# A change to a kernel

A Trainium2 kernel in raw Bass. Each change is traced through the code before it is run; then its result is given, and at the end why.

## The inputs

From the reference program:

~~~python
kernel_name = 'mk_xattn_ffn_d2_seqx_r4_1ce000'
~~~

The reference program's inputs, by name, type and shape:

~~~text
x: float32 [16, 128, 256]
ctx_1024: float32 [16, 128, 256]
L0_xattn_igate_kernel: float32 [768, 4]
L0_xattn_igate_bias: float32 [4]
L0_xattn_fgate_kernel: float32 [768, 4]
L0_xattn_fgate_bias: float32 [4]
L0_xattn_outnorm_scale: float32 [256]
L0_ffn_w_gate: float32 [768, 256]
L0_ffn_w_up: float32 [768, 256]
L0_ffn_w_down: float32 [256, 768]
L1_xattn_w_q: float32 [256, 256]
L1_xattn_b_q: float32 [256]
L1_xattn_w_k: float32 [256, 256]
L1_xattn_b_k: float32 [256]
L1_xattn_w_v: float32 [256, 256]
L1_xattn_b_v: float32 [256]
L1_xattn_w_o: float32 [256, 256]
L1_xattn_b_o: float32 [256]
L1_ffn_w_router: float32 [256, 8]
L1_ffn_wi: float32 [8, 256, 1024]
L1_ffn_wo: float32 [8, 1024, 256]
~~~

## The kernel

This version passes the check below. Parts that the changes do not touch are left out, as marked.

~~~python
from contextlib import ExitStack
import numpy as np
import concourse.bass as bass
from concourse import mybir
F32 = mybir.dt.float32
BF16 = mybir.dt.bfloat16
I32 = mybir.dt.int32
U32 = mybir.dt.uint32
I16 = mybir.dt.int16
U16 = mybir.dt.uint16
ALU = mybir.AluOpType
ACT = mybir.ActivationFunctionType
AX = mybir.AxisListType
P = 128
# ... lines 15 to 17 left out
WIDE = 64
# ... lines 19 to 31 left out
    last = first + 2 * turns if turns else first
# ... lines 33 to 59 left out
def build(nc, A, out):
    x_d = A["x"].rearrange("b s d -> s b d")
    ctx_d = A["ctx_1024"].rearrange("b s d -> s b d")
    NB, S, D = A["x"].shape
    KD = D // P
    NH0 = A["L0_xattn_igate_bias"].shape[0]
    DH0 = D // NH0
    FF = A["L0_ffn_w_gate"].shape[0]
    FT = FF // P
    DH1, NH1 = 16, D // 16
    NE = A["L1_ffn_w_router"].shape[1]
    NF = A["L1_ffn_wi"].shape[2]
    NFT = NF // P
    NG, CAP, TOPK = 2, 160, 2
    TG = NB // NG
    ROWS = NG * CAP
    SPARE = CAP - P
    SELW = P + NG * SPARE
# ... lines 78 to 81 left out
    with ctx:
        def sb(name, shape, dt=F32):
            return ctx.enter_context(nc.sbuf_tensor(name, shape, dt))
        def sem(name):
            return ctx.enter_context(nc.semaphore(name))
        RW = D + NE
        xr_d = nc.dram_tensor("token_rows", (NB * S, RW), F32, kind="Internal").ap()
        out_rows = out.rearrange("b s d -> (b s) d")
        ident = sb("ident", [P, P])
# ... lines 91 to 95 left out
        ids = sb("ids", [P, 2 * NB + WIDE], BF16)
# ... lines 97 to 105 left out
        wrt_f = sb("wrt", [P, KD * NE + P])
        wrt = wrt_f[:, 0:KD * NE].rearrange("p (k e) -> p k e", k=KD)
        F3 = sb("F3", [P, 3072])
        T = F3[:, 0:512].rearrange("p (u d) -> p u d", u=2)
        XCT = F3[:, 512:1536].rearrange("p (u k n) -> p u k n", u=2, k=4)
# ... lines 111 to 118 left out
        XIT = sb("XIT", [P, KD * NB * S])
        KT = sb("KT", [P, KD, NB * S])
# ... lines 121 to 124 left out
        def view(o, *shape):
            n = int(np.prod(shape))
            names = "abcd"[:len(shape)]
            ap = arena[:, o:o + n]
            if len(shape) == 1:
                return ap
            kw = {names[k]: shape[k] for k in range(1, len(shape))}
            return ap.rearrange(f"p ({' '.join(names)}) -> p {' '.join(names)}", **kw)
# ... lines 133 to 144 left out
        WN = view(HALF + 4096, 3, 1536)
        LN = view(HALF + 4096 + 4608, 4, KD, D)
# ... lines 147 to 160 left out
        PR = view(0, 2, NH1, P)
        PT = view(4096, 2, NH1, P)
        KM = view(8192, 2, KD, 2, P)
        AO = view(9728, 2, D)
        AT = view(10240, 2, KD, P)
        OS = view(10752, 2, 4, P)
        HT = view(0, 2, NFT, ROWS)
        XE = view(5120, 2, 3, RW)
# ... lines 169 to 174 stand in the diff
        WO = view(20480, 2, NFT, D)
        wgate = view(11568, 6, BLK)
        late_b = view(11824, P // 2).bitcast(BF16)
        ident_b = view(11888, P // 2).bitcast(BF16)
        ST = sb("ST", [P, NB * NH0, 6])
        mean = sb("mean", [P, NB * NH0])
        rstd = sb("rstd", [P, NB * NH0])
        s1 = sb("s1", [P, NB * NH0])
        s2 = sb("s2", [P, NB * NH0])
# ... lines 184 to 216 left out
        place = XIT[:, 1536:1664].rearrange("p (g e t) -> p g e t", g=NG, e=NE)
        segm = XIT[:, 1792:2048]
        LW = XIT[:, 2240:2368].rearrange("p (b e) -> p b e", b=NB)
        cidx_f = XIT[:, 2592:2592 + NG * SELW].rearrange("p (g c) -> p g c", g=NG)
        digits = XIT[:, 3072:3456].bitcast(BF16).rearrange("p (u c) -> p u c", u=2)
        ids_f = XIT[:, 2560:2560 + 2 * NB].rearrange("p (b c) -> p b c", b=NB)
        pA = ctx.enter_context(nc.psum_tensor("pA", [P, 4, 512], F32))
        pB = ctx.enter_context(nc.psum_tensor("pB", [P, 2, 512], F32))
        pC = ctx.enter_context(nc.psum_tensor("pC", [P, 2, 512], F32))
        ps = [pA[:, i, :] for i in range(4)] + [pB[:, i, :] for i in range(2)] + [pC[:, i, :] for i in range(2)]
# ... lines 227 to 234 left out
        def chain(eng, name):
            count = [0]
            def link(ins):
                count[0] += 1
                ins.then_inc(s[name], 1)
                eng.wait_ge(s[name], count[0])
            return link
        XQ = 4
# ... lines 243 to 248 stand in the diff
        GATE_DVE = (0, 1, 2, 4, 5, 8, 11, 12)
        ORDER = (0, 1, 10, 2, 3, 4, 11, 12, 13, 14, 5, 6, 15, 7, 8, 9)
        OWN = (0, 1, 11, 15)
# ... lines 252 to 264 left out
        def places(part):
            return slice({"A": 0, "B": P, "F": 0}[part], {"A": P, "B": ROWS, "F": ROWS}[part])
        BANK_OF = (1, 1, 0, 0)
# ... lines 268 to 274 left out
        def _(sp):
            def bcast(dst, src):
                sp.dma_start(dst, src.partition_broadcast(P)).then_inc(s["small_in"], 16)
            def late(dst, src):
                sp.dma_start(dst, src.partition_broadcast(P)).then_inc(s["late_in"], 16)
            def quarter(dst, src, q, name):
                sp.dma_start(dst[:, 4 * q:4 * q + 4, :], src[:, 4 * q:4 * q + 4, :]).then_inc(s[name], 16)
# ... lines 282 to 286 left out
            sp.dma_start(gk[:, :, 0:NH0], A["L0_xattn_igate_kernel"].rearrange("(k p) h -> p k h", p=P)).then_inc(s["small_in"], 16)
            sp.dma_start(gk[:, :, NH0:2 * NH0], A["L0_xattn_fgate_kernel"].rearrange("(k p) h -> p k h", p=P)).then_inc(s["small_in"], 16)
# ... lines 289 to 292 left out
            sp.dma_start(WN[:, 0, :].rearrange("p (t d) -> p t d", t=FT), A["L0_ffn_w_up"].rearrange("(t p) d -> p t d", p=P)).then_inc(s["wbig_in"], 16)
            sp.dma_start(WN[:, 1, :].rearrange("p (t d) -> p t d", t=FT), A["L0_ffn_w_gate"].rearrange("(t p) d -> p t d", p=P)).then_inc(s["wbig_in"], 16)
            sp.dma_start(WN[:, 2, :].rearrange("p (t d) -> p t d", t=KD), A["L0_ffn_w_down"].rearrange("(t p) d -> p t d", p=P)).then_inc(s["wbig_in"], 16)
            for n, nme in ((1, "k"), (2, "v"), (0, "q")):
                sp.dma_start(LN[:, n], A[f"L1_xattn_w_{nme}"].rearrange("(k p) d -> p k d", p=P)).then_inc(s[f"w{nme}_in"], 16)
            for k in range(KD):
                for e in range(2):
                    sp.dma_start(LN[:, 3, k, :].rearrange("p (j e x) -> p j e x", j=4, e=2)[:, :, e],
                                 A["L1_xattn_w_o"].rearrange("(k p) (e j x) -> k p e j x", p=P, e=2, j=4)[k, :, e]).then_inc(s["wo_in"], 16)
# ... lines 302 to 325 left out
            def normed_out(q):
                if q < 3:
                    sp.wait_ge(s["xr_ready"], q + 2)
                if q >= 1:
                    sp.wait_ge(s["xr_act"], (0, 2, 4, 8)[q])
                sp.dma_start(xr[:, 4 * q:4 * q + 4, 0:D], XR[:, 4 * q:4 * q + 4, 0:D]).then_inc(s[f"xr_out{q // 2}"], 16)
            def probs_out(g):
                sp.wait_ge(s["probs"], g + 1)
                sp.dma_start(xr[:, g * TG:(g + 1) * TG, D:], LG[:, g * TG:(g + 1) * TG, :]).then_inc(s[f"xr_out{g}"], 16)
# ... lines 335 to 341 left out
            sp.wait_ge(s["rows_out"], 16 * 3 * NE)
            sp.wait_ge(s["x3_out"], 16 * XQ)
        @block.gpsimd
        def _(pool):
# ... lines 346 to 373 left out
                pool.wait_ge(s["w_rounded"], b + 1)
                nc.gpsimd.tensor_tensor(W_b(b), W_b(b), S_b(wsc, b).unsqueeze(2).broadcast_to([P, WB, BLK]), ALU.mult).then_inc(s["w_q"], 1)
            flat(NB, [(w_times, 0), (w_scale, 1)])
# ... lines 377 to 384 stand in the diff
            def split_keys(b, u, h):
                if isinstance(b, int) and b == 0:
                    pool.wait_ge(s["oi_ready"], NB)
                    pool.wait_ge(s["k_kept"], 8)
                free_after(pool, s["scores"], b)
                for r in range(2):
                    last = nc.gpsimd.tensor_tensor(KM[:, u, :, r, :], KT[:, :, cols(b, P)], par[:, r:r + 1].unsqueeze(2).broadcast_to([P, KD, P]), ALU.mult)
                last.then_inc(s["km_ready"], 1)
            def add_bo(b, u, h):
                pool.wait_ge(s["xn3"], b + 1)
                nc.gpsimd.tensor_tensor(at(X, b), at(X, b), bo[:, :], ALU.add).then_inc(s["bo_added"], 1)
# ... lines 396 to 409 left out
            pool.wait_ge(s["xr_ready"], 4)
# ... lines 411 to 420 left out
            def rows_in(i):
                e, part = PASSES[i]
                pool.wait_ge(s["token_ready"], i + 1)
                if part == "F":
                    pool.wait_ge(s["xe_tr"], i - 1)
                    pool.wait_ge(s["gcol_ready"], i - 1)
                for c in sorted(CHUNKS[part]):
                    indirect(e, c, xr_d[0:TG * S, :] if part == "A" else xr_d, XE[:, e % 2], True, (TG if part == "A" else NB) * S).then_inc(s[arrived(i)[0]], 16)
# ... lines 429 to 434 left out
            def sums_out(i):
                e, part = PASSES[i]
                for n, c in enumerate(CHUNKS[part]):
                    pool.wait_ge(s["y_ready"], PIECES[i] + n + 1)
# ... lines 439 to 447 stand in the diff
            rows_in(3)
            for i in range(1, len(PASSES)):
                if 4 <= i < len(PASSES) - 1:
                    rows_in(i + 1)
                sums_in(i)
                if i == 2:
                    rows_in(4)
                sums_out(i)
        @block.scalar
        def _(act):
            link = chain(act, "act_chain")
            def rsqrt(k, n, lo=0):
                act.wait_ge(s["ln_var"], k + 1)
                link(nc.scalar.activation(lnv[:, lo:lo + n], var[:, lo:lo + n], ACT.Ln))
                nc.scalar.activation(yv[:, lo:lo + n], lnv[:, lo:lo + n], ACT.Exp, scale=-0.5).then_inc(s["ln_y"], 1)
# ... lines 463 to 466 left out
            def copy_v(b):
                act.wait_ge(s[f"c_in{b // 4}"], 16)
                nc.scalar.activation(VU[:, b, :, 0:DH0], CX[:, b, :].rearrange("p (h d) -> p h d", h=NH0), ACT.Copy).then_inc(s["v_copied"], 1)
            def xt_keep(p):
                act.wait_ge(s["tx_done"], p + 1)
                nc.scalar.activation(XITv[:, :, 2 * p * P:(2 * p + 2) * P], ps[p % 2][:, :].rearrange("p (k n) -> p k n", k=KD), ACT.Copy, scale=0.125).then_inc(s["xt_ready"], 1)
            def ct_keep(p):
                act.wait_ge(s["tc_done"], p + 1)
                nc.scalar.activation(KT[:, :, 2 * p * P:(2 * p + 2) * P], ps[2 + p % 2][:, :].rearrange("p (k n) -> p k n", k=KD), ACT.Copy).then_inc(s["ct_ready"], 1)
# ... lines 476 to 486 left out
            def first_weights_copy(i):
                n = W_ORDER[i]
                act.wait_ge(s["wtr_done"], i + 1)
                nc.scalar.activation(wT[n - 9], ps[2 + i % 2][:, :].rearrange("p (k c) -> p k c", k=2), ACT.Copy).then_inc(s["wtr_copied"], 1)
# ... lines 491 to 501 left out
            def copy_u(b, u, h):
                act.wait_ge(s["av_done"], b + 1)
                nc.scalar.activation(at(HU, b), pC[:, u, 0:NH0 * (DH0 + 1)].rearrange("p (h d) -> p h d", h=NH0), ACT.Copy).then_inc(s["u_copied"], 1)
# ... lines 505 to 508 left out
                for b in (2 * t - 2, 2 * t - 1):
                    if b >= 0:
                        copy_u(b, b % 2, 0)
# ... lines 512 to 518 stand in the diff
                act.wait_ge(s["v_done"], 2 * c + 2)
                for e in range(KD):
                    nc.scalar.activation(KT[:, e, 512 * c:512 * c + 512], (pA, pB)[c % 2][:, e, :], ACT.Identity, bias=bk[:, e:e + 1]).then_inc(s["k_kept"], 1)
            def weights_copy(i):
# ... lines 523 to 526 left out
                nc.scalar.activation(dst, ps[2 + i % 2][:, :].rearrange("p (k c) -> p k c", k=2), ACT.Copy).then_inc(s["wtr_copied"], 1)
            act.wait_ge(s["late_in"], 16 * 6)
            for b in range(NB):
                head_norm(b)
                if b == 2:
                    rsqrt(3, HB * NH0, HB * NH0)
                if b == 3:
# ... lines 534 to 541 stand in the diff
                act.wait_ge(s["tr3_done"], b + 1)
                nc.scalar.activation(XITv[:, :, b * P:(b + 1) * P], ps[b % 2][:, 0:2 * P].rearrange("p (k n) -> p k n", k=2), ACT.Copy).then_inc(s["xit_ready"], 1)
            for b in range(NB):
# ... lines 545 to 547 left out
            def evacuate(dst, name, c, f):
                act.wait_ge(s[f"{name}_done"], c * FT + f + 1)
                nc.scalar.activation(dst[:, f, cols(c, 512)], ps[2 + f][:, :], ACT.Copy).then_inc(s[f"{name}_out"], 1)
# ... lines 551 to 558 left out
            def g_to_int(b):
                if b >= 4:
                    act.wait_ge(s["gs_done"], b - 3)
                nc.scalar.activation(GI[:, b % 4], F_b(G, b), ACT.Copy, scale=sc[:, 7:8]).then_inc(s["g_int_act"], 1)
# ... lines 563 to 571 left out
            def sig_round(b):
# ... lines 573 to 575 left out
                nc.scalar.activation(SI[:, b % 2], SG[:, b % 2], ACT.Copy, scale=65536.0).then_inc(s["sig_int"], 1)
# ... lines 577 to 611 left out
            def o_late(n):
# ... lines 613 to 615 left out
                nc.scalar.activation(OI[:, :, :], F_b(U, LATE[n]), ACT.Copy, scale=sc[:, 13:14]).then_inc(s["o_int"], 1)
# ... lines 617 to 623 left out
            def xt_copy(p):
# ... lines 625 to 628 left out
                nc.scalar.activation(XC4[c % 2][:, :, (p % 2) * 2 * P:(p % 2 + 1) * 2 * P], ps[TURN_BANK[p]][:, :].rearrange("p (k n) -> p k n", k=KD), ACT.Copy).then_inc(s["c_xt"], 1)
# ... lines 630 to 651 left out
            def os_copy(b, u):
                act.wait_ge(s["pv_done"], b + 1)
                free_after(act, s["o_tr"], b)
                nc.scalar.activation(OS[:, u], ps[5 if b < NB - 1 else 0][:, :].rearrange("p (t n) -> p t n", t=4), ACT.Copy).then_inc(s["os_ready"], 1)
            def pt_copy(b, u, g):
# ... lines 657 to 659 left out
                bank = pC[:, BANK_OF[g], :] if b < NB - 1 else ps[g][:, :]
                nc.scalar.activation(PT[:, u, 4 * g:4 * g + 4, :], bank.rearrange("p (k n) -> p k n", k=4), ACT.Copy).then_inc(s["pt_ready"], 1)
            def at_copy(b, u):
                act.wait_ge(s["a_tr"], b + 1)
                free_after(act, s["o_done"], b)
                nc.scalar.activation(AT[:, u], ps[OUT_BANK[b]][:, 0:2 * P].rearrange("p (k n) -> p k n", k=2), ACT.Copy).then_inc(s["at_ready"], 1)
            def xt4(p):
                act.wait_ge(s["d_tr"], p + 1)
# ... lines 668 to 679 stand in the diff
            xt_copy(4)
            xt_copy(5)
            q_out(1, 0)
            q_out(1, 1)
            rsqrt(7, 4, 12)
# ... lines 685 to 723 left out
            act.wait_ge(s["xr_ready"], 1)
# ... lines 725 to 727 left out
            xt4(0)
            xt4(1)
            at_copy(NB - 1, u)
# ... lines 731 to 747 stand in the diff
                e, part = PASSES[i]
                u = e % 2
                act.wait_ge(s["xe_tr"], i + 1)
# ... lines 751 to 757 stand in the diff
                    last = nc.scalar.activation(XET[:, u, k, n], ps[k][:, 0:n.stop - n.start], ACT.Copy)
                last.then_inc(s["xet_ready"], 1)
            def relu(i):
                e, part = PASSES[i]
                if part == "F":
                    act.wait_ge(s["ec_done"], PIECES[i - 1])
                n = places(part)
                for f in range(NFT):
                    act.wait_ge(s["h_done"], i * NFT + f + 1)
                    nc.scalar.activation(HT[:, e % 2, f, n], ps[2 + f % 2][:, 0:n.stop - n.start], ACT.Relu).then_inc(s["h_relu"], 1)
            for i in range(len(PASSES)):
                xet(i)
                relu(i)
        @block.vector
        def _(dve):
# ... lines 773 to 786 left out
            def variance(n, factor=None, lo=0):
                r = slice(lo, lo + n)
                if factor is None:
                    V_.tensor_tensor(var[:, r], s3[:, r], lnv[:, r], ALU.add).then_inc(s["ln_var"], 1)
                else:
# ... lines 792 to 794 left out
                    V_.tensor_scalar(var[:, r], s1[:, r], EPS, None, ALU.add).then_inc(s["ln_var"], 1)
# ... lines 796 to 799 left out
            def inverse_roots(k, n, factor=None, lo=0):
                r = slice(lo, lo + n)
                dve.wait_ge(s["ln_y"], k + 1)
                link(V_.tensor_tensor(s1[:, r], yv[:, r], yv[:, r], ALU.mult))
                link(V_.tensor_tensor(s1[:, r], s1[:, r], var[:, r], ALU.mult))
                link(V_.tensor_scalar(s1[:, r], s1[:, r], -0.5, 1.5, ALU.mult, ALU.add))
                link(V_.tensor_tensor(rstd[:, r], s1[:, r], yv[:, r], ALU.mult))
                if factor is not None:
                    link(V_.tensor_tensor(rstd[:, r], rstd[:, r], factor, ALU.mult))
# ... lines 809 to 882 left out
            V_.tensor_tensor_scan(mT[:, :], zT[:, :], aT[:, :], -3e38, ALU.add, ALU.max).then_inc(s["fgate_dve"], 1)
# ... lines 884 to 887 left out
            V_.tensor_tensor(nmx[:, :, :], cs, AG[:, :, 0:NH0], ALU.add).then_inc(s["fgate_dve"], 1)
# ... lines 889 to 894 left out
            def w_round(b):
                dve.wait_ge(s["w_in_steps"], b + 1)
                V_.tensor_scalar(W_b(b), W_b(b), ROUND, -ROUND, ALU.add, ALU.add).then_inc(s["w_rounded"], 1)
            def weigh(b, u, h):
# ... lines 899 to 901 left out
                V_.scalar_tensor_tensor(out=HC[:, u].rearrange("p (r k) n -> p r (k n)", r=2), in0=HD[:, u].rearrange("p (r k) n -> p r (k n)", r=2),
                                        scalar=1.0, in1=(pB, pA)[u][:, 0:2, 0:2 * P], op0=ALU.min, op1=ALU.mult).then_inc(s["c_ready"], 1)
# ... lines 904 to 910 left out
            def denominators(h):
                if h == 0:
                    dve.wait_ge(s["fgate_act"], 2)
                rows = slice(h * HB, (h + 1) * HB)
# ... lines 915 to 920 left out
            def head_scale(h):
                inverse_roots(2 + h, HB * NH0, den[:, 1, half[h]], h * HB * NH0)
                V_.scalar_tensor_tensor(out=s2[:, half[h]], in0=mean[:, half[h]], scalar=-1.0, in1=rstd[:, half[h]], op0=ALU.mult, op1=ALU.mult).then_inc(s["head_stat"], 1)
            for t in range(NB // 2 + 1):
# ... lines 925 to 927 left out
                if t == 0:
                    w_steps()
# ... lines 930 to 940 stand in the diff
                if t == 5:
                    denominators(0)
                if t == 6:
                    sums(HB * NH0)
            def values_kept(c):
                for i in range(2):
                    dve.wait_ge(s["v_done"], 2 * c + i + 1)
                    V_.tensor_tensor(V[:, 4 * c + 2 * i:4 * c + 2 * i + 2, :, 0:DH1], pC[:, i, :].rearrange("p (b h d) -> p b h d", b=2, h=NH1),
                                     bv[:, :].rearrange("p (h d) -> p h d", h=NH1).unsqueeze(1).broadcast_to([P, 2, NH1, DH1]), ALU.add).then_inc(s["v_kept"], 1)
# ... lines 950 to 952 left out
            values_kept(0)
            head_scale(1)
            def last_head(b, u, h):
                V_.tensor_scalar(at(HU, b)[:, NH0 - 1, 0:DH0], at(HU, b)[:, NH0 - 1, 0:DH0], mean[:, cols(b * NH0 + NH0 - 1, 1)], rstd[:, cols(b * NH0 + NH0 - 1, 1)], ALU.subtract, ALU.mult).then_inc(s["last_normed"], 1)
            def add_heads(b, u, h):
                dve.wait_ge(s["h_scaled"], b + 1)
                V_.tensor_tensor(at(X, b).rearrange("p (h d) -> p h d", h=NH0), at(X, b).rearrange("p (h d) -> p h d", h=NH0), at(HN, b), ALU.add).then_inc(s["x1_ready"], 1)
            def stats2(b, u, h):
# ... lines 961 to 974 stand in the diff
                dve.wait_ge(s["gmT"], k + 1)
                V_.tensor_reduce(gr[0:1, 0:n], ps[5 if k == 3 else 0][0:1, 0:n * P].rearrange("p (c n) -> p c n", c=n), AX.X, ALU.max).then_inc(s["gr_ready"], 1)
# ... lines 977 to 994 left out
            def x_int(c):
                part = XITv[:, :, cols(c, 512)]
                V_.tensor_scalar(part, part, sc[:, 1:2], ROUND, ALU.mult, ALU.add).then_inc(s["offset"], 1)
                dve.wait_ge(s["offset"], c + 1)
                V_.tensor_scalar(part, part, -ROUND, QMAX, ALU.add, ALU.min).then_inc(s["xi_ready"], 1)
# ... lines 1000 to 1143 left out
                V_.tensor_tensor(at(X, b), ps[OUT_BANK[b]][:, 2 * P:4 * P], at(X, b), ALU.add).then_inc(s["x3_ready"], 1)
# ... lines 1145 to 1147 left out
            def attn_out(b, u):
# ... lines 1149 to 1152 left out
                V_.tensor_tensor(AO[:, u, :].rearrange("p (h d) -> p h d", h=NH1), o[:, :, 0:DH1], rs[:, u, :].unsqueeze(2).broadcast_to([P, NH1, DH1]), ALU.mult).then_inc(s["ao_ready"], 1)
# ... lines 1154 to 1157 left out
            def less_max(b, u):
                dve.wait_ge(s["rm_ready"], b + 1)
                for e in range(2):
# ... lines 1161 to 1163 left out
                    V_.tensor_tensor(PR[:, u, part], sco[:, part], rm[:, u, part].unsqueeze(2).broadcast_to([P, part.stop - part.start, P]), ALU.add).then_inc(s["s_sub"], 1)
            def norm4(p):
                normed(XR[:, 2 * p, 0:D], 2 * p)
                normed(XR[:, 2 * p + 1, 0:D], 2 * p + 1).then_inc(s["xr_ready"], 1)
# ... lines 1168 to 1200 left out
            stats4(NB - 1)
            dve.wait_ge(s["row_stats"], 3 * NB)
            variances(4, D, None, 12)
# ... lines 1204 to 1222 stand in the diff
                return ap.unsqueeze(2).broadcast_to([P, TG, NE])
            def largest(g):
                link(V_.tensor_reduce(r1[:, rows(g)], LW[:, rows(g), :], AX.X, ALU.max))
            def less_largest(g):
                V_.tensor_tensor(LG[:, rows(g), :], LW[:, rows(g), :], per_e(r1[:, rows(g)]), ALU.subtract).then_inc(s["lg_sub"], 1)
            def choose(g, k):
                link(V_.tensor_tensor(q1[:, rows(g), :], LW[:, rows(g), :], per_e(r1[:, rows(g)]), ALU.is_equal))
                link(V_.tensor_tensor(q1[:, rows(g), :], q1[:, rows(g), :], rank8[:, rows(g), :], ALU.mult))
                link(V_.tensor_reduce(r1[:, rows(g)], q1[:, rows(g), :], AX.X, ALU.max))
                return V_.tensor_tensor(OH[:, k, g].rearrange("p t e -> p e t"), q1[:, rows(g), :].rearrange("p t e -> p e t"),
                                        per_e(r1[:, rows(g)]).rearrange("p t e -> p e t"), ALU.is_equal)
            def chosen_off(g):
                link(V_.scalar_tensor_tensor(out=LW[:, rows(g), :], in0=OH[:, 0, g], scalar=-3e38, in1=LW[:, rows(g), :], op0=ALU.mult, op1=ALU.add))
            def second(g):
                largest(g)
                choose(g, 1).then_inc(s["oh_ready"], 1)
            NC = TOPK * TG * NE
            def tile_sums(g):
                dve.wait_ge(s["oh_ready"], 2 * g + 1)
                V_.tensor_tensor_scan(cum[:, g * NC:(g + 1) * NC], segm[:, g * NC:(g + 1) * NC], OHs[:, g * NC:(g + 1) * NC], 0.0, ALU.mult, ALU.add).then_inc(s["oh_ready"], 1)
            def probabilities(g):
                dve.wait_ge(s["lg_exp"], g + 1)
                link(V_.tensor_reduce(r1[:, rows(g)], LG[:, rows(g), :], AX.X, ALU.add))
                link(V_.reciprocal(r1[:, rows(g)], r1[:, rows(g)]))
                V_.tensor_tensor(LG[:, rows(g), :], LG[:, rows(g), :], per_e(r1[:, rows(g)]), ALU.mult).then_inc(s["probs"], 1)
            def find_places(g):
                dve.wait_ge(s["cnt_done"], g + 1)
# ... lines 1250 to 1255 stand in the diff
                for b in range(g * TG, (g + 1) * TG):
                    last = V_.tensor_scalar(SEL[:, e % 2, b, :], cidx[:, g, :], place[:, g, e, b % TG:b % TG + 1], None, ALU.is_equal)
                last.then_inc(s["sel_ready"], 1)
            def digits_kept(i):
                e, part = PASSES[i]
                n = slice(SELW * GROUPS[part][0], SELW * (GROUPS[part][-1] + 1))
                dve.wait_ge(s["id_done"], i + 1)
                V_.tensor_copy(digits[:, e % 2, n], ps[7][:, n]).then_inc(s["id_kept"], 1)
            def number(i):
                e, part = PASSES[i]
                dve.wait_ge(s["id_sum"], i + 1)
                for n, c, c1 in {"A": ((P, 0, 1),), "B": ((P, 1, 2), (SHORT, 2, 3)), "F": ((P, 0, 2), (SHORT, 2, 3))}[part]:
                    last = V_.tensor_scalar(token[0:n, cols(e, 1), c:c1].squeeze(1), ps[7][0:n, NG * SELW + c:NG * SELW + c1], float(NB * S), None, ALU.add)
                last.then_inc(s["token_ready"], 1)
            def gate_column(i):
# ... lines 1271 to 1276 left out
                V_.tensor_copy(gcol[:, e % 2, c], XE[:, e % 2, c, D + e]).then_inc(s["gcol_ready"], 1)
            def add_rows(i):
# ... lines 1279 to 1282 left out
                for n, c in enumerate(CHUNKS[part]):
                    dve.wait_ge(s["ec_done"], PIECES[i] + n + 1)
                    if c == 2:
                        V_.tensor_copy(YH[:, :], ps[6][SHORT:2 * SHORT, 0:D]).then_inc(s["y_half"], 1)
                        dve.wait_ge(s["y_half"], 2 * (i - 2) + 1)
                        V_.tensor_tensor(YH[:, :], ps[6][0:SHORT, 0:D], YH[:, :], ALU.add).then_inc(s["y_half"], 1)
                        dve.wait_ge(s["y_half"], 2 * (i - 2) + 2)
                        V_.scalar_tensor_tensor(out=YG[0:SHORT, 2, :], in0=YH[:, :], scalar=gcol[0:SHORT, u, 2:3], in1=YG[0:SHORT, 2, :],
                                                op0=ALU.mult, op1=ALU.add).then_inc(s["y_ready"], 1)
# ... lines 1292 to 1325 stand in the diff
            gate_column(1)
            number(3)
            for g in range(NG):
                select(2, g)
            add_rows(1)
            digits_kept(4)
            gate_column(2)
            number(4)
# ... lines 1334 to 1346 left out
        def _(pe):
            mm, tr = nc.tensor.matmul, nc.tensor.transpose
            def keep_busy(bank, n):
                for _ in range(n):
                    mm(bank[:, 0:P], ident[:, :], ident[:, :], start=True, stop=True)
# ... lines 1352 to 1398 left out
            def weights_turn(i, halves=(0, 1)):
# ... lines 1400 to 1406 left out
                for k in halves:
                    for c in range(2):
                        if n < 6:
                            src = WN[:, n // 3, (2 * (n % 3) + c) * D + k * P:(2 * (n % 3) + c) * D + (k + 1) * P]
                        elif n < 9:
                            src = WN[:, 2, c * FF + (2 * (n - 6) + k) * P:c * FF + (2 * (n - 6) + k + 1) * P]
                        else:
                            src = LN[:, n - 9, c, k * P:(k + 1) * P]
# ... lines 1415 to 1589 left out
            def value_group(b, u, g):
                pe.wait_ge(s["pt_ready"], 4 * b + g + 1)
                bank = ps[5 if b < NB - 1 else 0]
# ... lines 1593 to 1633 left out
            def o_turn(b, u):
# ... lines 1635 to 1637 left out
                else:
                    pe.wait_ge(s["ao_ready"], NB - 2)
# ... lines 1640 to 1642 left out
            def a_turn(b, u):
                pe.wait_ge(s["ao_ready"], b + 1)
                if 1 <= b < NB - 2:
                    pe.wait_ge(s["x3_ready"], b)
# ... lines 1647 to 1658 left out
            def d_turn(p):
                if p in (0, 1, 2, 5):
                    pe.wait_ge(s["xr_ready"], (0, 1, 2, 5).index(p) + 1)
                else:
                    pe.wait_ge(s["xr_act"], 2 * (3, 4, 6, 7).index(p) + 2)
                if p >= 2:
                    pe.wait_ge(s["d_xt"], p - 1)
                else:
                    pe.wait_ge(s["pt_ready"], 4 * NB)
                for k in range(KD):
# ... lines 1669 to 1700 stand in the diff
            c_turn(4)
            scores1(0, 0)
            c_turn(5)
            pe.wait_ge(s["x2_ready"], NB)
# ... lines 1705 to 1707 left out
            for t in range(NB - 1):
# ... lines 1709 to 1722 left out
                if t == 4:
                    pe.wait_ge(s["x3_ready"], 2)
# ... lines 1725 to 1757 left out
            a_turn(NB - 1, u)
            a_out(NB - 2, 1 - u)
# ... lines 1760 to 1774 stand in the diff
                mm(ps[5][:, g * NC:(g + 1) * NC], stri[:, :], OHs[:, g * NC:(g + 1) * NC], start=True, stop=False)
                pe.wait_ge(s["oh_ready"], 2 * g + 2)
                mm(ps[5][:, g * NC:(g + 1) * NC], onesb[:, :], cum[:, g * NC:(g + 1) * NC], start=False, stop=True).then_inc(s["cnt_done"], 1)
            def e_tokens(i):
                e, part = PASSES[i]
# ... lines 1780 to 1789 stand in the diff
                e, part = PASSES[i]
                u, o = e % 2, NG * SELW
                pe.wait_ge(s["id_kept"], i + 1)
                for c in GROUPS[part]:
                    last = mm(ps[7][:, o + c:o + c + 1], digits[:, u, c * SELW:c * SELW + P], pick[:, 0:1], start=True, stop=True)
                if part != "A":
# ... lines 1796 to 1816 stand in the diff
                u, n = e % 2, places(part)
# ... lines 1818 to 1825 stand in the diff
                        e_tokens(3)
                    if i == 1 and f == 5:
                        e_places(3)
                    if 4 <= i < len(PASSES) - 1 and f == 1:
                        e_tokens(i + 1)
                    if 4 <= i < len(PASSES) - 1 and f == 3:
                        e_places(i + 1)
                    if i * NFT + f >= 2:
                        pe.wait_ge(s["h_relu"], i * NFT + f - 1)
                    for k in range(KD):
                        last = mm(ps[2 + f % 2][:, 0:n.stop - n.start], WI[:, u, k, f * P:(f + 1) * P], XET[:, u, k, n], start=(k == 0), stop=(k == KD - 1))
                    last.then_inc(s["h_done"], 1)
            def e_out(i):
                e, part = PASSES[i]
                u = e % 2
                pe.wait_ge(s[f"wo_in{u}"], (e // 2 + 1) * 16)
                if i >= 1:
                    pe.wait_ge(s["y_ready"], PIECES[i])
                if part != "A":
                    for f in range(NFT):
                        pe.wait_ge(s["h_relu"], i * NFT + f + 1)
                        o = (f % 2) * SHORT
                        last = mm(ps[6][o:o + SHORT, 0:D], HT[:, u, f, 2 * P:ROWS], WO[:, u, f, :], start=(f < 2), stop=(f >= NFT - 2))
                    last.then_inc(s["ec_done"], 1)
                if i == 2:
                    e_places(4)
                full = [c for c in CHUNKS[part] if c < 2]
                for c in full:
                    if c == full[-1] and part != "A" and i + 1 < len(PASSES):
# ... lines 1855 to 1882 stand in the diff
_INS = ["x", "ctx_1024", "L0_xattn_igate_kernel", "L0_xattn_igate_bias", "L0_xattn_fgate_kernel", "L0_xattn_fgate_bias",
        "L0_xattn_outnorm_scale", "L0_ffn_w_gate", "L0_ffn_w_up", "L0_ffn_w_down", "L1_xattn_w_q", "L1_xattn_b_q",
# ... lines 1885 to 1902 left out
~~~

## The check

Each version is built for the chip and then run in the instruction-level simulator with its race detector on. The run must end, and the outputs must be finite and agree with the reference within bounds. A version can fail by a data race, a semaphore race, a deadlock, NaN or inf, wrong values, a read of memory that it has not written, or a refusal by the build. The simulator fills memory that was never written with NaN and refuses most reads of bytes that still belong to an earlier tile.

## Change 1, to the kernel above

~~~diff
--- before.py
+++ after.py
@@ -169,6 +169,8 @@
         XET = view(6704, 2, KD, ROWS)
         YG = view(7984, 3, D)
         SEL = view(8752, 2 * NB * SELW // 2).bitcast(BF16).rearrange("p (u b c) -> p u b c", u=2, b=NB)
+        SELF = [F3[:, 1536:3072].rearrange("p (b c) -> p b c", b=TG), view(2560, TG, SELW)]
+        SELH = [t.bitcast(BF16).rearrange("p b (c h) -> p b c h", h=2)[:, :, :, 1] for t in SELF]
         XR = view(12160, NB, RW)
         YH = view(12160 - D, D)[0:SHORT]
         WI = view(16384, 2, KD, NF)
@@ -243,6 +245,7 @@
         W_ORDER = (10, 11, 9, 12, 0, 1, 2, 3, 4, 5, 6, 7, 8)
         TURN_BESIDE = (0, 2, 4, 5, 7, 8, 10, 11, 13)
         HB = NB // 2
+        ALL_HEADS = 13
         WB = 3 * 48 // NB
         W1 = NB - 4
         LATE = range(2, 10)
@@ -377,8 +380,8 @@
             pool.wait_ge(s["late_in"], 16 * 6)
             def h_scale(b, u, h):
                 pool.wait_ge(s["h_normed"], b + 1)
-                if b >= HB:
-                    pool.wait_ge(s["last_normed"], b - HB + 1)
+                if b >= ALL_HEADS:
+                    pool.wait_ge(s["last_normed"], b - ALL_HEADS + 1)
                 nc.gpsimd.tensor_tensor(at(HN, b), at(HN, b), oscale[:, :].rearrange("p (h d) -> p h d", h=NH0), ALU.mult).then_inc(s["h_scaled"], 1)
             for b in range(NB):
                 h_scale(b, 0, 0)
@@ -439,9 +442,9 @@
                     indirect(e, c, out_rows, YG, False).then_inc(s["rows_out"], 16)
             pool.wait_ge(s["xr_out0"], 16 * 3)
             rows_in(0)
-            rows_in(1)
             pool.wait_ge(s["x3_out"], 16 * XQ)
             sums_in(0)
+            rows_in(1)
             pool.wait_ge(s["xr_out1"], 16 * 3)
             rows_in(2)
             sums_out(0)
@@ -512,7 +515,7 @@
             rsqrt(2, HB * NH0)
             def head_norm(b):
                 act.wait_ge(s["head_stat"], 1 + b // HB)
-                for n in range(NH0 if b < HB else NH0 - 1):
+                for n in range(NH0 if b < ALL_HEADS else NH0 - 1):
                     last = nc.scalar.activation(at(HU, b)[:, n, 0:DH0], at(HU, b)[:, n, 0:DH0], ACT.Identity, scale=rstd[:, cols(b * NH0 + n, 1)], bias=s2[:, cols(b * NH0 + n, 1)])
                 last.then_inc(s["h_normed"], 1)
             def keys(c):
@@ -534,8 +537,7 @@
                     keys(0)
                 if b == 7:
                     keys(1)
-                if b == 13:
-                    keys(2)
+            keys(2)
             rsqrt(4, NB)
             keys(3)
             def copy_x(b):
@@ -668,12 +670,6 @@
                 nc.scalar.activation(KT[:, :, 2 * p * P:(2 * p + 2) * P], ps[1 + p % 2][:, :].rearrange("p (k n) -> p k n", k=KD), ACT.Copy).then_inc(s["d_xt"], 1)
             def norm4_act(b):
                 nc.scalar.activation(XR[:, b, 0:D], at(X, b), ACT.Identity, scale=rstd[:, b:b + 1], bias=s2[:, b:b + 1]).then_inc(s["xr_act"], 1)
-            def lt_copy():
-                act.wait_ge(s["d_lg"], 1)
-                nc.scalar.activation(XCT[:, 0].rearrange("p k n -> p (k n)"), ps[7][:, :], ACT.Copy).then_inc(s["d_lt"], 1)
-            def lt4_copy():
-                act.wait_ge(s["d_lg"], 2)
-                nc.scalar.activation(XCT[:, 1, 0, :], ps[6][:, P:2 * P], ACT.Copy).then_inc(s["d_lt"], 1)
             def exp4(g):
                 act.wait_ge(s["lg_sub"], g + 1)
                 nc.scalar.activation(LG[:, g * TG:(g + 1) * TG, :], LG[:, g * TG:(g + 1) * TG, :], ACT.Exp).then_inc(s["lg_exp"], 1)
@@ -731,17 +727,15 @@
             xt4(2)
             xt4(3)
             norm4_act(8)
-            lt_copy()
+            rsqrt(9, 4, 12)
             norm4_act(9)
-            rsqrt(9, 4, 12)
             xt4(4)
             xt4(5)
-            lt4_copy()
             act.wait_ge(s["xr_ready"], 5)
             for b in range(12, NB):
                 norm4_act(b)
+            xt4(6)
             exp4(0)
-            xt4(6)
             xt4(7)
             exp4(1)
             def xet(i):
@@ -751,7 +745,8 @@
                 if part == "F":
                     act.wait_ge(s["h_done"], (i - 1) * NFT)
                 if part == "A":
-                    nc.scalar.activation(XET[:, u, :, 0:P], ps[u][:, 0:2 * P].rearrange("p (k n) -> p k n", k=KD), ACT.Copy).then_inc(s["xet_ready"], 1)
+                    src = ps[1][:, 0:2 * P].rearrange("p (k n) -> p k n", k=KD) if i else pA[:, 0:2, 0:P]
+                    nc.scalar.activation(XET[:, u, :, 0:P], src, ACT.Copy).then_inc(s["xet_ready"], 1)
                     return
                 n = places(part)
                 for k in range(KD):
@@ -930,11 +925,11 @@
                 if t == NB // 2 - 1:
                     terms(HB * NH0, DH0, den[:, 1, half[0]])
                     variance(HB * NH0, den[:, 1, half[0]])
+                if t == NB // 2:
+                    head_scale(0)
                 for b in (2 * t - 2, 2 * t - 1):
                     if b >= 0:
                         w_round(b)
-                if t == NB // 2:
-                    head_scale(0)
                 for b in (2 * t - 2, 2 * t - 1):
                     if b >= 0:
                         head_stats(b, 0, 0)
@@ -961,14 +956,16 @@
                 dve.wait_ge(s["x1_ready"], b + 1)
                 V_.bn_stats(at(ST, b), at(X, b)).then_inc(s["row_stats"], 1)
             for t in range(NB + 1):
-                if HB <= t + 2 < NB:
+                if ALL_HEADS <= t + 2 < NB:
                     last_head(t + 2, 0, 0)
                 if t < NB:
                     add_heads(t, 0, 0)
                 if t >= 1:
                     stats2(t - 1, 0, 0)
-                if t in (6, 14):
-                    values_kept(1 + t // 14)
+                if t == 4:
+                    values_kept(1)
+                if t == 9:
+                    values_kept(2)
             dve.wait_ge(s["row_stats"], NB)
             moments(4, NB, D)
             def global_max(k, n):
@@ -1204,19 +1201,12 @@
             dve.wait_ge(s["tables"], 1)
             V_.tensor_copy(cidx[:, :, :], cidx_f)
             V_.tensor_copy(ids[:, 0:2 * NB].rearrange("p (b c) -> p b c", b=NB), ids_f)
-            inverse_roots(9, 4, None, 12)
-            V_.scalar_tensor_tensor(out=s2[:, 12:16], in0=mean[:, 12:16], scalar=-1.0, in1=rstd[:, 12:16], op0=ALU.mult, op1=ALU.mult).then_inc(s["xr_ready"], 1)
-            def logits_0():
-                dve.wait_ge(s["d_bk"], 1)
-                part = ps[4][:, :].rearrange("p (r c k e) -> p c r k e", r=4, c=2, k=2)[:, :, :, :, 0:NE]
-                link(V_.tensor_copy(LW[:, 0:8, :].rearrange("p (c r) e -> p c r e", c=2), part[:, :, :, 0]))
-                link(V_.tensor_tensor(LW[:, 0:8, :].rearrange("p (c r) e -> p c r e", c=2), part[:, :, :, 1],
-                                      LW[:, 0:8, :].rearrange("p (c r) e -> p c r e", c=2), ALU.add))
-            def logits_1():
-                dve.wait_ge(s["d_bk"], 2)
-                dve.wait_ge(s["d_row"], 4)
-                V_.tensor_copy(LW[:, 8:12, :], ps[6][:, 2 * P:3 * P].rearrange("p (r e) -> p r e", r=4)[:, :, 0:NE])
-                link(V_.tensor_copy(LW[:, 12:16, :], ps[6][:, 0:4 * NE].rearrange("p (b e) -> p b e", b=4)))
+            def last_rows_scale():
+                inverse_roots(9, 4, None, 12)
+                V_.scalar_tensor_tensor(out=s2[:, 12:16], in0=mean[:, 12:16], scalar=-1.0, in1=rstd[:, 12:16], op0=ALU.mult, op1=ALU.mult).then_inc(s["xr_ready"], 1)
+            def logits(g):
+                dve.wait_ge(s["d_row"], TG * (g + 1))
+                link(V_.tensor_copy(LW[:, rows(g), :], ps[6][:, g * TG * NE:(g + 1) * TG * NE].rearrange("p (b e) -> p b e", b=TG)))
             def rows(g):
                 return slice(g * TG, (g + 1) * TG)
             def per_e(ap):
@@ -1250,6 +1240,9 @@
                 link(V_.scalar_tensor_tensor(out=tmp[:, g].rearrange("p e k t -> p (e k t)"), in0=ps[5][:, g * NC:(g + 1) * NC], scalar=1.0,
                                              in1=OHs[:, g * NC:(g + 1) * NC], op0=ALU.add, op1=ALU.mult))
                 link(V_.tensor_tensor(place[:, g], tmp[:, g, :, 0, :], tmp[:, g, :, 1, :], ALU.add))
+            def select_full(e):
+                for b in range(TG):
+                    V_.tensor_scalar(SELF[e][:, b, :], cidx_f[:, 0, :], place[:, 0, e, b:b + 1], None, ALU.is_equal).then_inc(s["sel_full"], 1)
             def select(e, g):
                 if e >= 2 and g == 0:
                     dve.wait_ge(s["id_done"], e + 1)
@@ -1292,34 +1285,35 @@
                     else:
                         V_.scalar_tensor_tensor(out=YG[:, c, :], in0=ps[4 + c][:, 0:D], scalar=gcol[:, u, c:c + 1], in1=YG[:, c, :],
                                                 op0=ALU.mult, op1=ALU.add).then_inc(s["y_ready"], 1)
-            logits_0()
+            logits(0)
             largest(0)
             less_largest(0)
+            last_rows_scale()
             link(choose(0, 0))
             chosen_off(0)
             second(0)
             tile_sums(0)
             probabilities(0)
             find_places(0)
-            select(0, 0)
-            logits_1()
+            select_full(0)
+            select_full(1)
+            logits(1)
             digits_kept(0)
             largest(1)
             less_largest(1)
+            link(choose(1, 0))
             number(0)
-            select(1, 0)
-            link(choose(1, 0))
             chosen_off(1)
+            second(1)
             digits_kept(1)
-            second(1)
-            number(1)
             tile_sums(1)
             probabilities(1)
             find_places(1)
+            number(1)
             select(0, 1)
+            select(1, 1)
+            digits_kept(2)
             gate_column(0)
-            digits_kept(2)
-            select(1, 1)
             number(2)
             add_rows(0)
             digits_kept(3)
@@ -1669,32 +1663,11 @@
                     for r in range(2):
                         last = tr(ps[1 + p % 2][:, (2 * k + r) * P:(2 * k + r + 1) * P], XR[:, 2 * p + r, k * P:(k + 1) * P], ident[:, :])
                 last.then_inc(s["d_tr"], 1)
-            def d_logits():
-                pe.wait_ge(s["d_xt"], 4)
-                pe.wait_ge(s["ao_ready"], NB - 1)
-                for c in range(2):
-                    for k in range(KD):
-                        last = mm(ps[7][32 * (2 * c + k):32 * (2 * c + k) + 32, :], wrt_f[:, k * NE:k * NE + 32],
-                                  KT[:, k, 512 * c:512 * c + 512], start=True, stop=True)
-                last.then_inc(s["d_lg"], 1)
-            def d_logits4():
-                pe.wait_ge(s["d_xt"], 6)
-                pe.wait_ge(s["ao_ready"], NB)
-                for k in range(KD):
-                    for r in range(4):
-                        last = mm(ps[6][32 * r:32 * r + 32, P:2 * P], wrt_f[:, k * NE:k * NE + 32], KT[:, k, (8 + r) * P:(9 + r) * P], start=(k == 0), stop=(k == KD - 1))
-                last.then_inc(s["d_lg"], 1)
-            def d_back4():
-                pe.wait_ge(s["d_lt"], 2)
-                tr(ps[6][:, 2 * P:3 * P], XCT[:, 1, 0, :], ident[:, :]).then_inc(s["d_bk"], 1)
-            def d_back():
-                pe.wait_ge(s["d_lt"], 1)
-                for r in range(4):
-                    last = tr(ps[4][:, r * P:(r + 1) * P], XCT[:, 0, r, :], ident[:, :])
-                last.then_inc(s["d_bk"], 1)
             def d_row(b):
+                if b == 0:
+                    pe.wait_ge(s["ao_ready"], NB)
                 pe.wait_ge(s["d_xt"], b // 2 + 1)
-                o = (b % 4) * NE
+                o = b * NE
                 for k in range(KD):
                     last = mm(ps[6][:, o:o + NE], KT[:, k, b * P:(b + 1) * P], wrt[:, k, :], start=(k == 0), stop=(k == KD - 1))
                 last.then_inc(s["d_row"], 1)
@@ -1760,15 +1733,14 @@
             d_turn(2)
             a_out(NB - 1, u)
             d_turn(3)
-            d_logits()
+            for b in range(TG):
+                d_row(b)
             d_turn(4)
-            d_back()
+            keep_busy(ps[7], 2)
             d_turn(5)
-            keep_busy(ps[7], 2)
-            d_logits4()
+            for b in range(TG, 12):
+                d_row(b)
             keep_busy(ps[7], 3)
-            d_back4()
-            keep_busy(ps[7], 4)
             NC = TOPK * TG * NE
             def count(g):
                 pe.wait_ge(s["oh_ready"], 2 * g + 1)
@@ -1780,10 +1752,13 @@
                 if i >= 1:
                     pe.wait_ge(s["token_ready"], i)
                 for g in GROUPS[part]:
-                    pe.wait_ge(s["sel_ready"], i + 1 if i < 4 else 2 * e + g + 1)
+                    if part == "A":
+                        pe.wait_ge(s["sel_full"], TG * (i + 1))
+                    else:
+                        pe.wait_ge(s["sel_ready"], i - 1 if part == "B" else 2 * e + g - 1)
                     for b in range(g * TG, (g + 1) * TG):
                         o = 32 * (b % 4)
-                        last = mm(ps[7][o:o + 32, g * SELW:(g + 1) * SELW], ids[:, 2 * b:2 * b + 32], SEL[:, e % 2, b, :],
+                        last = mm(ps[7][o:o + 32, g * SELW:(g + 1) * SELW], ids[:, 2 * b:2 * b + 32], SELH[e][:, b, :] if part == "A" else SEL[:, e % 2, b, :],
                                   start=(b % TG < 4), stop=(b % TG >= 4))
                 last.then_inc(s["id_done"], 1)
             def e_places(i):
@@ -1796,21 +1771,31 @@
                     mm(ps[7][0:SHORT, o + 2:o + 3], digits[:, u, P:SELW], pick[:, 0:1], start=True, stop=False)
                     last = mm(ps[7][0:SHORT, o + 2:o + 3], digits[:, u, SELW + P:2 * SELW], pick[:, 0:1], start=False, stop=True)
                 last.then_inc(s["id_sum"], 1)
+            def e_select(i):
+                if i >= 1:
+                    pe.wait_ge(s["xet_ready"], i)
+                    pe.wait_ge(s["sel_full"], TG * (i + 1))
+                    for k in range(KD):
+                        for b in range(TG):
+                            last = mm(ps[1][:, k * P:(k + 1) * P], XR[:, b, k * P:(k + 1) * P], SELF[i][:, b, 0:P], start=(b == 0), stop=(b == TG - 1))
+                else:
+                    pe.wait_ge(s["d_xt"], 7)
+                    for b in range(TG):
+                        pe.wait_ge(s["sel_full"], b + 1)
+                        for k in range(KD):
+                            last = mm(ps[k][:, 0:P], XR[:, b, k * P:(k + 1) * P], SELF[i][:, b, 0:P], start=(b == 0), stop=(b == TG - 1))
+                last.then_inc(s["xe_tr"], 1)
             def e_turn(i):
                 e, part = PASSES[i]
                 u = e % 2
                 name, n = arrived(i)
                 pe.wait_ge(s[name], n)
-                if i >= 1:
-                    pe.wait_ge(s["xet_ready"], i)
+                pe.wait_ge(s["xet_ready"], i)
                 for k in range(KD):
                     for c in sorted(CHUNKS[part]):
                         n = P if c < 2 else SHORT
-                        if part == "A":
-                            last = tr(ps[u][:, k * P:(k + 1) * P], XE[:, u, 0, k * P:(k + 1) * P], ident[:, :])
-                        else:
-                            o = c * P - places(part).start
-                            last = tr(ps[k][:, o:o + n], XE[0:n, u, c, k * P:(k + 1) * P], ident[0:n, 0:n])
+                        o = c * P - places(part).start
+                        last = tr(ps[k][:, o:o + n], XE[0:n, u, c, k * P:(k + 1) * P], ident[0:n, 0:n])
                 last.then_inc(s["xe_tr"], 1)
             def e_hidden(i):
                 e, part = PASSES[i]
@@ -1818,8 +1803,12 @@
                 pe.wait_ge(s["xet_ready"], i + 1)
                 pe.wait_ge(s[f"wi_in{u}"], (e // 2 + 1) * 16)
                 for f in range(NFT):
+                    if i == 0 and f == 1:
+                        e_tokens(0)
                     if i == 0 and f == 4:
-                        e_tokens(2)
+                        e_places(0)
+                    if i == 0 and f == 6:
+                        e_tokens(1)
                     if i == 2 and f == 4:
                         e_tokens(4)
                     if i == 1 and f == 2:
@@ -1855,28 +1844,30 @@
                         e_turn(i + 1)
                     for f in range(NFT):
                         if part == "A":
-                            if i == 0 and f == 1:
+                            if i == 0 and f == 3:
+                                count(1)
+                                e_places(1)
+                            if i == 0 and f == 4:
+                                e_select(1)
+                            if i == 0 and f == 5:
+                                e_tokens(2)
+                            if i == 0 and f == 7:
                                 e_places(2)
-                            if (i, f) in ((0, 4), (1, 6)):
-                                e_turn(i + 1)
+                            if i == 1 and f == 6:
+                                e_turn(2)
                             pe.wait_ge(s["h_relu"], i * NFT + f + 1)
                         last = mm(ps[4 + c][:, 0:D], HT[:, u, f, c * P:(c + 1) * P], WO[:, u, f, :], start=(f == 0), stop=(f == NFT - 1))
                     last.then_inc(s["ec_done"], 1)
             d_turn(6)
-            keep_busy(ps[7], 2)
+            keep_busy(ps[7], 3)
             d_turn(7)
+            d_row(12)
+            d_row(13)
+            keep_busy(ps[7], 4)
             count(0)
-            for b in range(12, NB):
-                d_row(b)
-            e_tokens(0)
-            e_places(0)
-            keep_busy(ps[4], 6)
-            e_tokens(1)
-            keep_busy(ps[4], 2)
-            e_places(1)
-            keep_busy(ps[4], 6)
-            count(1)
-            e_turn(0)
+            e_select(0)
+            d_row(14)
+            d_row(15)
             for i in range(len(PASSES)):
                 e_hidden(i)
                 e_out(i)
~~~

### Trace

1. Hunks in order.
 - New views SELF (F3 1536:3072, arena 2560:4096) and SELH, the upper bf16 halves.
 - ALL_HEADS = 13 replaces HB in h_scale, head_norm and last_head.
 - Pool: rows_in(1) moves after sums_in(0).
 - ACT: keys(2) moves after the head loop; lt_copy and lt4_copy go; rsqrt(9) moves before norm4_act(9); xt4(6) moves before exp4(0); xet(0) reads pA[:, 0:2, 0:P] and xet(1) reads bank 1.
 - DVE: head_scale(0) moves before w_round; values_kept(1) and (2) go to t = 4 and 9; logits(g) reads bank 6; last_rows_scale and select_full (semaphore sel_full) are new; the routing sequence is reordered.
 - PE: the transposed logits go and d_row does every tile; e_select is new; e_tokens(0), e_tokens(1), e_places(0), e_places(1) and count(1) move into e_hidden(0) and e_out(0).

2. SELF sizes. SPARE = 160-128 = 32 and SELW = 128+64 = 192, so TG*SELW = 8*192 = 1536 columns. F3[:, 1536:3072] has exactly 1536, and view(2560, 8, 192) ends at 4096. fp32 1.0 is 0x3F800000; its upper half 0x3F80 is bf16 1.0, and zero stays zero. SELH starts 2 bytes into a word, which is element-aligned for bf16, the rule the Trainium skill gives under "SBUF — State Buffer". The encoding is right. Other names for F3 columns 1536 up are in left-out lines.

3. Does SELF[1] lose its bytes to HT? HT is view(0, 2, NFT, ROWS), ending at 5120 where XE starts, so NFT = 8 and HT u=1 begins at 2560. relu(1) writes there after `h_done` 9. PE issues e_tokens(1) (e_hidden(0), f = 6) and e_select(1) (e_out(0), f = 4) before any matmul of e_hidden(1), and matmuls complete in program order. Earlier, PR u=1 held these bytes; d_row(0) waits `ao_ready` NB and logits(0) waits d_row 8 before DVE writes them. No overlap in time.

4. Head part. last_head runs for t+2 = 13, 14, 15, giving last_normed 1, 2, 3. h_scale(13), (14), (15) wait for `b - ALL_HEADS + 1` = 1, 2, 3. head_norm does all heads for b < 13 and NH0-1 from 13 on. Counts agree. values_kept(1) at t = 4 needs v_done 4, and values_kept(2) at t = 9 needs v_done 6; the PE side of those groups is left out, so its bank waits cannot be checked here.

5. Semaphore sel_full. The lines that create the entries of `s` are left out, so its existence is not judged.

6. PSUM of e_select. e_select(0) keeps one group in bank 0 and one in bank 1, so interleaving over b clears no live group's bits. Bank 1 was last read by xt4(6), covered by `d_xt` 7. e_select(1) finishes k=0 before k=1 starts in bank 1 and waits xet_ready 1, after xet(0) read both banks. e_turn(2) waits xet_ready 2. Shapes match: [P, 2, 128] into XET[:, u, :, 0:P]. Both operands are fp32 in SBUF.

7. Run of the last LayerNorm rows. variances(4, D, None, 12) on DVE precedes logits(0). PE d_row(0..7) needs d_xt 4, and ACT does xt4(3) before rsqrt(9), so logits(0) passes. last_rows_scale waits for rsqrt(9)'s ln_y and raises xr_ready to 5. ACT then does norms 12 to 15, PE d_turn(6) gets xr_act 6, ACT does xt4(6) and exp4(0) with lg_sub = 1. probabilities(0) gets lg_exp 1. count(0) gets oh_ready 1 and 2, and find_places(0) gets cnt_done 1. select_full(0) and (1) raise sel_full to 16.

8. PE continues: e_select(0) needs sel_full 1..8 and d_xt 7, both available, and raises xe_tr to 1. d_row(14) needs d_xt 8, which ACT's xt4(7) gives before exp4(1). d_row reaches 16 and logits(1) passes. So far everything moves.

9. Next DVE instruction after logits(1) is digits_kept(0): `dve.wait_ge(s["id_done"], i + 1)`, value 1. Who raises id_done? Only e_tokens: `last.then_inc(s["id_done"], 1)`. e_tokens(0) is now called only in e_hidden(0) under `if i == 0 and f == 1`. The old call in the PE tail, ahead of e_turn(0), is removed.

10. Can PE reach it? e_hidden(0) first executes `pe.wait_ge(s["xet_ready"], i + 1)`, value 1, before its f loop. xet_ready is raised by xet(0) on ACT. ACT's order is xt4(6), exp4(0), xt4(7), exp4(1), then the loop starting with xet(0).

11. Can ACT pass exp4(1)? It executes `act.wait_ge(s["lg_sub"], g + 1)`, value 2. less_largest(g) raises lg_sub by one; less_largest(0) made it 1. less_largest(1) stands on DVE after logits(1), digits_kept(0) and largest(1). DVE is held at digits_kept(0).

12. The circle is therefore DVE digits_kept(0) waits id_done 1; PE e_tokens(0) sits behind xet_ready 1; ACT xet(0) sits behind exp4(1), lg_sub 2; DVE less_largest(1) sits behind digits_kept(0). Before the change e_tokens(0) preceded e_turn(0) on PE and did not depend on xet, so the same DVE order was harmless. Could Pool break it? Pool raises none of id_done, xet_ready or lg_sub in the printed lines; its rows_in(0) waits token_ready 1, which number(0) gives later on DVE, so Pool stops too.

13. Remaining places. Pool rows_in(1) after sums_in(0) only delays a gather. e_tokens for part B waits sel_ready i-1 = 1 or 2, matching select(0, 1) and select(1, 1). Whether r1 shares bytes with s1, which last_rows_scale now writes between the uses of r1, lies in left-out lines.

14. Weighing: the circle uses only printed waits and fixed per-engine orders, so it holds on every schedule. No certain earlier race or illegal operand was found. The expected result is that the kernel stops with DVE, PE and ACT waiting on one another just after logits(1), before any expert pass finishes.

Verdict before the run: it deadlocks (chance of passing: 3 in 100).

### Result

The version failed with a data race.

~~~text
PsumBankConflict: PSUM bank conflict (core 0): PE WRITE(pC) and the earlier DVE READ(pC) both use PSUM bank 6, partitions 0-31, and nothing orders them: the earlier instruction is DVE instruction #725 and engine PE is only synchronized with DVE instructions through #722.
Prior Instruction I-3393 : DVE TensorCopy wait:S[d_row]>=8 out=[dt.float32@XIT_set+2240:[[4096, 128], [1, 64]]] in=[dt.float32@pC_set:[[1024, 128], [1, 64]]]  update:S[dve_chain]++1
Current Instruction I-5956 :  PE Matmult wait:S[d_xt]>=5 out=[dt.float32@pC_set+64:[[1024, 128], [1, 8]]] in=[dt.float32@wrt_set:[[144, 128], [1, 8]], dt.float32@KT_set+1024:[[4096, 128], [1, 128]]] start_tensor_calc=True stop_tensor_calc=False tile_size=(128, 128) tile_position=(0, 0) 
~~~

## Trying a fix

DVE #725, waiting `d_row` >= 8, is the copy in `logits(0)`; it reads 64 columns of `pC` bank 6. The PE write at `pC` +64, waiting `d_xt` >= 5 and reading KT +1024, is `d_row(8)`: 8*NE = 64, 8 // 2 + 1 = 5, 8*P = 1024. Its columns are disjoint, but the bank is the same. PE is synchronized only through DVE #722. The change's `logits(0)` and second `d_row` loop share bank 6 with no wait after the read. The repair needs a DVE signal from after the copy: `lg_sub` 1 comes from `less_largest(0)`, behind the linked copy. Waiting in `d_row(8)` covers every later tile. The separate circle of step 12 also holds, so `digits_kept(0)` moves behind `less_largest(1)`.

~~~diff
--- before.py
+++ after.py
@@ -1299,7 +1299,7 @@
             select_full(1)
             logits(1)
-            digits_kept(0)
             largest(1)
             less_largest(1)
+            digits_kept(0)
             link(choose(1, 0))
             number(0)
@@ -1665,4 +1665,6 @@
                 last.then_inc(s["d_tr"], 1)
             def d_row(b):
+                if b == TG:
+                    pe.wait_ge(s["lg_sub"], 1)
                 if b == 0:
                     pe.wait_ge(s["ao_ready"], NB)
~~~

`lg_sub` 1 follows the read of bank 6 and needs only `d_row` 8, already issued by PE, so the new wait closes no circle. `lg_sub` 2 then frees `exp4(1)`, `xet(0)` and `e_tokens(0)` before DVE waits for `id_done`. The printed waits of `count(1)` and the later passes advance in order. The remaining risk is a third fault in left-out aliases of F3 or in left-out waits; passing is more likely than not. Chance of passing: 77 in 100.

The patched version passed the check.

The pass confirms that no unordered access to bank 6 remains and that the patched order ends; it was not run on a chip. The wait cures the race and gives up the overlap of `d_row(8)` with `logits(0)` to `less_largest(0)`. The `digits_kept(0)` move was not tested alone; `exp4(1)` behind `xet(0)` would also open the circle. In the forecast, "needs only `d_row` 8" is false: DVE also passes `dve.wait_ge(s["tables"], 1)` and `row_stats` first.

## Why change 1 failed

A PE write and a DVE read of one PSUM bank and quadrant need an order between them, whichever columns they touch; the message reports such a pair, and its operands show disjoint columns. Before the change, `logits_0` read bank 4, and `logits_1` read bank 6 only after `d_bk` 2 and `d_row` 4, when PE's logits work in that bank was done.

The second rule is for the circle: a wait must not stand ahead, on its own engine, of the instruction that its signal needs through other engines. Before the change PE issued `e_tokens(0)` ahead of anything that needed `xet(0)`.

On hardware the results could be wrong when the accesses overlap. The Trainium skill's "PSUM — Partial Sum Buffer" reports `PSUM_COLLISION` and wrong read data for such pairs, at disjoint columns too.

The trace in hindsight. Step 7 left the race out. It closed the first read with "so logits(0) passes", checking only that the wait could be met and not what PE writes next. Step 6 covered PSUM for `e_select` alone, so step 14's "No certain earlier race" had no check behind it. `for b in range(TG, 12):` with `ps[6][:, o:o + NE]` and the single wait on `d_xt` shows the open pair. Tiles 12 to 15 were already safe from `logits(0)`: `d_turn(6)` needs `xr_act` 6, which follows `xr_ready` 5 from `last_rows_scale`.

The circle of steps 9 to 12 stands on the printed waits, but no run met it: the race came first, and the patched version lacks it.

To carry over. When a change gathers results into one PSUM bank and one engine reads the first part, check that the producer's next write to that bank, in the same quadrant, is ordered after the read, directly or through other engines, even at disjoint columns. Do this before following later waits to a deadlock.
